# A change to a kernel

A Trainium2 kernel in raw Bass. Each change is traced through the code before it is run; then its result is given, and at the end why.

## The inputs

From the reference program:

~~~python
kernel_name = 'mk_gnn_resnorm_d4_gnn_r16_58fa3b'
~~~

The reference program's inputs, by name, type and shape:

~~~text
x: float32 [6250, 128]
src: int32 [100000]
dst: int32 [100000]
edge_weight: float32 [100000]
L0_gnn_W1: float32 [128, 128]
L0_gnn_b1: float32 [128]
L0_gnn_W2: float32 [128, 128]
L0_gnn_b2: float32 [128]
L0_gnn_W3: float32 [128, 128]
L0_gnn_b3: float32 [128]
L1_gnn_Wl: float32 [128, 128]
L1_gnn_bl: float32 [128]
L1_gnn_Wr: float32 [128, 128]
L1_gnn_br: float32 [128]
L1_gnn_We: float32 [1, 128]
L1_gnn_att: float32 [4, 32]
L1_gnn_bias: float32 [128]
L2_gnn_Wl1: float32 [128, 256]
L2_gnn_bl1: float32 [256]
L2_gnn_Wr1: float32 [128, 256]
L2_gnn_Wl2: float32 [256, 128]
L2_gnn_bl2: float32 [128]
L2_gnn_Wr2: float32 [256, 128]
L3_gnn_W1: float32 [128, 128]
L3_gnn_b1: float32 [128]
L3_gnn_W2: float32 [128, 128]
L3_gnn_b2: float32 [128]
~~~

## The kernel

This version passes the check below. Parts that the changes do not touch are left out, as marked.

~~~python
from contextlib import ExitStack
import concourse.bass as bass
from concourse import mybir
ALU = mybir.AluOpType
ACT = mybir.ActivationFunctionType
AX = mybir.AxisListType
F32 = mybir.dt.float32
I32 = mybir.dt.int32
U32 = mybir.dt.uint32
I16 = mybir.dt.int16
H16 = mybir.dt.float16
BF = mybir.dt.bfloat16
R32 = mybir.dt.float32r
P = 128
U = 8
RING = 4
# ... lines 17 to 26 stand in the diff
MOST = 7
# ... lines 28 to 33 stand in the diff
    E = src.shape[0]
    H, HC = gatt.shape
    TILES = -(-N // P)
    CT = TILES + 1
    NC = CT * P
    CHUNKS = -(-E // P)
    VISITS = -(-(CHUNKS + TILES - 1) // (U * RING)) * U * RING
    GROUPS = VISITS // U
    ROUNDS = GROUPS // RING
    VT = -(-VISITS // P)
    COLS = -(-E // (P * 16)) * 16
# ... lines 45 to 69 stand in the diff
            return ctx.enter_context(nc.sbuf_tensor(name, shape, dt))
        def pb(name, shape, dt=F32):
            return ctx.enter_context(nc.psum_tensor(name, shape, dt))
        def sem(name):
            return ctx.enter_context(nc.semaphore(name))
        def dram(name, shape, dt=F32):
            return nc.dram_tensor(name, shape, dt, kind="Internal").ap()
        tab = [dram(f"tab{k}", (NPAD, D)) for k in range(3)]
        edge_key = dram("edge_key", (CH2, P), I32)
# ... lines 79 to 89 stand in the diff
        iota_f = sb("iota_f", [P, P])
# ... lines 91 to 95 left out
        EXT = H + H + 1
        GW = D + EXT
        EXT0 = -(-TILES * GW // 64) * 64
        QB = 2 * 7 * P
        HP0 = CT * HPW // 2
# ... lines 101 to 107 stand in the diff
        work_at = -(-nc.sbuf_base // 32) * 32
        work = sb("work", [P, WORKW])
# ... lines 110 to 112 left out
        idxA = sb("idxA", [P, VP], I32)
        relA = sb("relA", [P, VP])
        wA = sb("wA", [P, VP])
        tiles_row = sb("tiles_row", [1, VP], I32)
        tvT = sb("tvT", [VT, P], I32)
# ... lines 118 to 127 left out
        stat = sb("stat", [P, 3, TILES])
# ... lines 129 to 139 stand in the diff
        s_pe = sem("s_pe")
        s_ev = [sem("s_ev0"), sem("s_ev1")]
# ... lines 142 to 150 left out
        s_coh = sem("s_coh")
# ... lines 152 to 167 stand in the diff
        s_used = sem("s_used")
# ... lines 169 to 177 left out
        s_turned = [sem(f"s_turned{j}") for j in range(TURNED)]
# ... lines 179 to 198 left out
        block = ctx.enter_context(nc.Block())
# ... lines 200 to 220 stand in the diff
        relR = Vf[:, 3 * VP:4 * VP].rearrange("p (g e) -> p g e", g=VT)
        othR = Vf[:, 4 * VP:5 * VP].rearrange("p (g e) -> p g e", g=VT)
        firsts = Vf[0:1, 5 * VP:5 * VP + COLS]
        cv, tv, tv128, tvc = [lst[:, 8 * k:8 * k + VT] for k in range(4)]
        cvi = lst[:, 32:32 + VT].bitcast(I32)
        workh = work[:, :].bitcast(H16)
        ohl = workh[:, 0:2 * P * U].rearrange("p (b n u) -> p b n u", b=2, u=U)
# ... lines 228 to 267 stand in the diff
        qbuf = [work[:, WIDEN + j * QB:WIDEN + (j + 1) * QB].rearrange("p (a t n) -> p a t n", a=2, n=P) for j in range(2)]
        halves = big[:, HALFAT:HALFAT + HALVES * SWEEPS[0] * P // 2].bitcast(H16).rearrange("p (j c) -> p j c", j=HALVES)
        turned = [a.bitcast(H16).rearrange("p (t c) -> p t c", c=P)
# ... lines 271 to 303 left out
        BT = 7
# ... lines 305 to 313 left out
        def staggered(first, second):
            names = []
# ... lines 316 to 323 stand in the diff
        ORDER += ["rows of keys", "rows of weights"] + [f"rows of scores {h}" for h in range(H)]
# ... lines 325 to 327 left out
        ORDER += [f"q {n}" for n in range(NB)] + [f"unmap 4 {n}" for n in range(NB)]
# ... lines 329 to 336 stand in the diff
        TABLES = ["x_l", "x3", "h3"]
# ... lines 338 to 349 left out
        FIRST = [sum(SWEEPS[:w]) for w in range(len(SWEEPS))]
# ... lines 351 to 357 left out
        def registers(engine, row, first, n, most):
            return nc.values_load_multi_w_load_instructions(
# ... lines 360 to 366 stand in the diff
            engine.dma_start(to[FULL:FULL + 1, 0:E - FULL * COLS],
# ... lines 368 to 374 stand in the diff
            sp.wait_ge(s_edges, EDGES)
            sp.wait_ge(s_tail, 16)
            sp.wait_ge(s_go, go("sources"))
            for to, of in ((edge_key, dst_far), (edge_oth, src_any), (edge_w, w_row)):
                sp.dma_start(to.rearrange("c e -> (c e)").rearrange("(p c) -> p c", c=COLS), of).then_inc(s_list, 16)
            sp.wait_ge(s_list, 48)
            with nc.allow_non_contiguous_dma(reason="the first key of each chunk"):
                sp.dma_start(firsts_i[:, 0:CH2], edge_key[:, 0:1].rearrange("c a -> a c")).then_inc(s_first, 16)
# ... lines 383 to 392 left out
            for k, b in enumerate((b1, b2, b3, sbl2, mb1, mb2, gbl, gbr, gbias, gWe.rearrange("a b -> (a b)"), gatt.rearrange("a b -> (a b)"))):
                sp.dma_start(brow[:, k, :], b.rearrange("(a f) -> a f", a=1).to_broadcast([P, D])).then_inc(s_w, 16)
            with nc.allow_non_contiguous_dma(reason="256 numbers, one to a partition"):
                sp.dma_start(bcol[:, :], sbl1.rearrange("(a f) -> f a", a=2)).then_inc(s_w, 16)
# ... lines 397 to 409 stand in the diff
                        m = strip_no(k, w, s)
# ... lines 411 to 418 stand in the diff
                    sp.wait_ge(s_up, up(name, n))
# ... lines 420 to 439 left out
            sp.wait_ge(s_go, go("nodes"))
            dense_strips(3)
            sp.wait_ge(s_pe, BATCH[f"q {NB - 1}"] + 1)
            dense_strips(4)
            rows_out("x3", X)
            def turned_tiles(r):
                for s in range(TILES):
# ... lines 447 to 453 stand in the diff
            turned_tiles(1)
# ... lines 455 to 458 left out
            sp.dma_start(out[(TILES - 1) * P:N, :], X[0:NODES_LAST, TILES - 1, :]).then_inc(s_out, 16)
            sp.wait_ge(s_out, 16 * (NB + 1))
        @block.gpsimd
        def _(pool):
            pool.memset(dst_far, FAR).then_inc(s_const, 1)
            pool.memset(src_far, FAR).then_inc(s_const, 1)
            pool.memset(w_row, 0.0).then_inc(s_const, 1)
            pool.wait_ge(s_const, 3)
            tail_row(pool, src_far, src, s_tail)
            pool.memset(X[:, TILES - 1, :], 0.0).then_inc(s_const, 1)
            pool.memset(ident[:, :], 0.0).then_inc(s_const, 1)
            pool.memset(ones[:, :], 1.0).then_inc(s_const, 1)
            pool.memset(zeros[:, :], 0.0).then_inc(s_const, 1)
            pool.memset(epsb[:, :], EPS).then_inc(s_const, 1)
            pool.iota(iota_i, pattern=[[1, P]], base=0, channel_multiplier=0).then_inc(s_const, 1)
# ... lines 474 to 494 stand in the diff
                    pool.sem_inc(s_pass, 1)
                    for u in range(U):
                        pool.indirect_dma_start(msg[:, j, u, :], None, tab[0][:, :],
                                                bass.IndirectOffsetOnAxis(ap=stage[:, j * U + u:j * U + u + 1].bitcast(U32), axis=0)).then_inc(s_gath[j], 16)
            def column_rows(r):
                pool.wait_ge(s_tab, stored(("x3", "h3")[r]))
                pool.wait_ge(s_pe, BATCH[f"unmap 4 {NB - 1}" if r == 0 else f"mean 0 {NB - 1}"] + 1)
# ... lines 502 to 507 left out
        def _(act):
# ... lines 509 to 524 left out
            def high(n, of, relu=False):
                tiles = slice(n * BT, (n + 1) * BT)
                act.activation(rows2[:, tiles, 0:D], of[:, tiles, :], ACT.Relu if relu else ACT.Copy).then_inc(s_hi, 1)
            def first(k, n):
                tiles = split_tiles(n)
                act.wait_ge(s_xcol[n], 16 * (tiles.stop - tiles.start) * (k - PASSES + 1))
                act.copy(parts[0][:, tiles, :], V[:, tiles, :]).then_inc(s_hi, 1)
            def middle(k, n):
                tiles = split_tiles(n)
# ... lines 534 to 541 left out
            def widen(k, w, s):
# ... lines 543 to 546 left out
                act.copy(wides[:, 2 * m % QUEUE, 0:SPLIT * P], halves[:, m % HALVES, 0:SPLIT * P]).then_inc(s_widea, 1)
# ... lines 548 to 554 left out
            batch_of = lambda buf, n: buf[:, n * BT:(n + 1) * BT, :]
# ... lines 556 to 573 stand in the diff
            for k in range(3):
# ... lines 575 to 625 left out
        @block.tensor
# ... lines 627 to 635 stand in the diff
                    pe.wait_ge(s_ev[b % 2], (b - 2) // 2 + 1)
            def quiet(name):
                for h in range(2):
                    pe.wait_ge(s_ev[h], (BATCH[name] + 1 - h) // 2)
            def turn(name, sources):
                b = BATCH[name]
                room(b)
                for i, m in enumerate(sources):
                    last = pe.transpose(pm[0:m.shape[1], b % 2, i * P:i * P + m.shape[0]], m, ident[0:m.shape[0], 0:m.shape[0]])
                last.then_inc(s_pe, 1)
# ... lines 646 to 650 left out
            def products(b, pairs):
                room(b)
                for i, ab in enumerate(pairs):
                    for n, (lhsT, rhs) in enumerate(ab):
                        last = pe.matmul(pm[:, b % 2, i * P:(i + 1) * P], lhsT, rhs, start=(n == 0), stop=(n == len(ab) - 1))
# ... lines 656 to 663 stand in the diff
            pe.matmul(pm[:, b % 2, 0:512], ones[0:1, :], firsts[:, 0:512], start=True, stop=True)
            pe.matmul(pm[:, b % 2, 512:COLS], ones[0:1, :], firsts[:, 512:COLS], start=True, stop=True).then_inc(s_pe, 1)
            pe.wait_ge(s_go, go("cvA"))
# ... lines 667 to 680 left out
            pe.wait_ge(s_go, go("counted columns"))
            room(b)
            for t in range(TILES):
                pe.matmul(pm[:, b % 2, t:t + 1], Q16[:, 0, t, :], cnt16[:, t:t + 1], start=True, stop=False)
                last = pe.matmul(pm[:, b % 2, t:t + 1], Q16[:, 1, t, :], cnt16[:, t + 1:t + 2], start=False, stop=True)
# ... lines 686 to 755 stand in the diff
                        m = strip_no(k, w, s)
                        if w == 0 and s % BT == 0:
                            pe.wait_ge(s_hp, split_no(k, s // BT) + 1)
                        for i in range(tiles):
# ... lines 760 to 769 left out
                            q, at = (2 * m, i) if i < SPLIT else (2 * m + 1, i - SPLIT)
# ... lines 771 to 799 left out
            with pe.Fori(0, ROUNDS) as i:
                for j in range(RING):
# ... lines 802 to 805 left out
                    tiles = registers(mybir.EngineType.PE, tiles_row, i * (RING * U) + j * U, U, TILES - 1)
# ... lines 807 to 885 left out
        def _(dve):
            n_chain = [0]
            n_go = [0]
            def link(ins):
                n_chain[0] += 1
                ins.then_inc(s_chain, 1)
                dve.wait_ge(s_chain, n_chain[0])
            def reached(name):
                n_go[0] += 1
                assert go(name) == n_go[0], name
                dve.sem_inc(s_go, 1)
# ... lines 897 to 905 left out
            def evac(name, of):
                b = BATCH[name]
                dve.wait_ge(s_pe, b + 1)
                of(pmv(b % 2))
                dve.sem_inc(s_ev[b % 2], 1)
            def evacs(name, of):
                for n in range(NB):
# ... lines 913 to 923 stand in the diff
            link(dve.tensor_scalar(col, dst_far, pcol[:, 0:1], float(NC - 1), ALU.add, ALU.min))
# ... lines 925 to 931 left out
            link(dve.tensor_copy(clo, part_i))
# ... lines 933 to 949 stand in the diff
            link(dve.tensor_tensor(firsts, firsts, chunk_no[0:1, :], ALU.add))
            reached("firsts A")
            b = BATCH["broadcast A"]
            dve.wait_ge(s_pe, b + 1)
# ... lines 954 to 956 left out
            dve.sem_inc(s_ev[b % 2], 1)
# ... lines 958 to 962 left out
            evac("tvA", lambda s: link(dve.tensor_copy(tvT[:, :], s[0:VT, 0, :])))
            reached("tvT A")
            wide8 = lambda a, first, n: a[:, first].rearrange("p (o u) -> p o u", o=1).to_broadcast([P, n, U])
            with dve.Fori(0, STEPS // 2) as i:
                for h in range(2):
                    first = bass.ds(i * (2 * U) + h * U, U)
# ... lines 969 to 1002 left out
            dve.sem_inc(s_ev[b % 2], 1)
            link(dve.reciprocal(degin[:, :], degin[:, :]))
            reached("degrees")
            evac("turn mW", lambda s: link(dve.tensor_copy(W[:, 13:15, :], s[:, 0:2, :])))
# ... lines 1007 to 1137 stand in the diff
                                           nn[:, :, n * BT:(n + 1) * BT].rearrange("p a (t o) -> p a t o", o=1).to_broadcast([P, 2, BT, P]), ALU.is_equal)
                link_q.then_inc(s_q, 1)
                n_q[0] += 1
            def second(k, n, of, floor=False):
                tiles = slice(n * BT, (n + 1) * BT)
                dve.wait_ge(s_hi, split_no(k, n) + 1)
                to, high = rows2[:, tiles, D:2 * D], rows2[:, tiles, 0:D]
# ... lines 1145 to 1149 left out
            def rest(k, n):
                tiles = split_tiles(n)
                dve.wait_ge(s_hi, split_no(k, n) + 1)
                dve.tensor_tensor(V[:, tiles, :], V[:, tiles, :], parts[0][:, tiles, :], ALU.subtract).then_inc(s_rest, 1)
            def low(k, n):
                tiles = split_tiles(n)
# ... lines 1156 to 1165 left out
            def widen(k, w, s):
                m, tiles = strip_no(k, w, s), SWEEPS[w]
# ... lines 1168 to 1196 left out
            def layer_norm(m, name, rows_of_batch=None):
                tiles = lambda a, n: a[:, n * BT:(n + 1) * BT]
                for n in range(NB):
# ... lines 1200 to 1204 left out
                    dve.sem_inc(s_mean, 1)
# ... lines 1206 to 1211 left out
                    arose(name, n)
# ... lines 1213 to 1219 stand in the diff
                    dve.sem_inc(s_src, 1)
# ... lines 1221 to 1256 left out
            with dve.Fori(0, ROUNDS) as i:
                for j in range(RING):
                    g8 = i * (RING * U)
                    at = i * (RING * 6) + 6 * j
# ... lines 1261 to 1495 left out
~~~

## The check

Each version is built for the chip and then run in the instruction-level simulator with its race detector on. The run must end, and the outputs must be finite and agree with the reference within bounds. A version can fail by a data race, a semaphore race, a deadlock, NaN or inf, wrong values, a read of memory that it has not written, or a refusal by the build. The simulator fills memory that was never written with NaN and refuses most reads of bytes that still belong to an earlier tile. The race detector takes semaphore waits and drains, with what follows from them, as order. Queue order serves between TensorE's matmuls and transposes, except in the row-tile case below; on another engine it does not order a compute instruction's write after an earlier compute instruction's read, whatever the distance. It also counts as data races, when nothing orders them, two engines on one PSUM bank and 32-partition quadrant, reads included; two matmuls from different row tiles of one tiling mode into one bank and quadrant; and two Pool instructions in which different Q7 cores both read or both write the same 16 partitions, the cores being counted from each operand's start partition. A wait on an engine's compute instruction covers its earlier compute instructions. Most reads of SBUF or PSUM bytes last written under another tensor's name are refused, padding included.

## Change 1, to the kernel above

~~~diff
--- before.py
+++ after.py
@@ -17,10 +17,6 @@
 EPS = 1e-5
 FAR = 1 << 20
 BIG = 1e30
-BU = 14
-SUPER = 4
-SLOTS = 15
-WSLOTS = SUPER * BU + 1
 HPW = 386
 SWEEPS = (13, 13, 12, 12)
 SPLIT = 6
@@ -28,6 +24,9 @@
 HALVES = 5
 QUEUE = 5
 TURNED = 3
+LANDING = 4
+BATCHED = 28
+WIDTH = 1024
 def build(nc, x, src, dst, edge_weight, W1, b1, W2, b2, W3, b3, gWl, gbl, gWr, gbr, gWe, gatt, gbias,
           sWl1, sbl1, sWr1, sWl2, sbl2, sWr2, mW1, mb1, mW2, mb2, out):
     N, D = x.shape
@@ -45,25 +44,16 @@
     EPAD = COLS * P
     CH2 = EPAD // P
     NPAD = TILES * P
-    BINS = TILES + 1
     NODES_LAST = N - (TILES - 1) * P
     TW = TILES * P
     VP = VT * P
     STEPS = COLS // U
     HALF = COLS // 2
-    BLOCKS = TILES * CT
-    BGROUPS = -(-(CH2 + BLOCKS - 1) // (BU * 2 * SUPER)) * 2 * SUPER
-    BVIS = BGROUPS * BU
-    SUPERS = BGROUPS // SUPER
-    SLABS = 7
-    SLAB = BVIS // SLABS
-    KT = 7
-    KW = CH2 // KT
-    WIN = WSLOTS * P
-    ADJ = BLOCKS + WSLOTS + BU
-    assert D == P and CH2 == COLS and CH2 >= CHUNKS and N + P - 1 <= NC and COLS <= 2048
-    assert SLAB * SLABS == BVIS and SLAB <= 512 and KW * KT == CH2 and KW <= P and STEPS % 2 == 0
-    assert sum(SWEEPS) == CT and SLOTS * P <= 2048 and BVIS - CH2 >= BLOCKS
+    DUMP = P * COLS
+    ROWQ = NC // 256
+    assert D == P and CH2 == COLS and CH2 >= CHUNKS and N + P - 1 <= NC and COLS <= WIDTH and STEPS % 2 == 0
+    assert ROWQ * 256 == NC and DUMP % 256 == 0 and NPAD < 8191 and NC <= 8192 and COLS <= 2048 and COLS % (BATCHED * LANDING) == 0
+    assert sum(SWEEPS) == CT
     ctx = ExitStack()
     with ctx:
         def sb(name, shape, dt=F32):
@@ -79,11 +69,10 @@
         edge_oth = dram("edge_oth", (CH2, P), I32)
         edge_w = dram("edge_w", (CH2, P))
         gathered = dram("gathered", (VISITS // U * P, U * D))
-        adj = dram("adj", (P, ADJ * P), H16)
+        cells = dram("cells", (DUMP + NPAD * NC, 1), H16)
+        adj = cells[DUMP:DUMP + NPAD * NC, :].rearrange("(n c) o -> n (c o)", c=NC)
         ident = sb("ident", [P, P])
-        identh = sb("identh", [P, P], BF)
         ones = sb("ones", [P, P])
-        lower = sb("lower", [P, P])
         zeros = sb("zeros", [P, P])
         epsb = sb("epsb", [P, 1])
         pcol = sb("pcol", [P, 2])
@@ -101,7 +90,7 @@
         T2AT = -(-HP0 // 64) * 64
         HALFAT = TILES * 2 * P
         WIDEN = QUEUE * MOST * P
-        BIGW = max(EXT0 + VISITS * EXT, 2 * TW, HALFAT + HALVES * SWEEPS[0] * P // 2, T2AT + CT * P // 2, WIN + P)
+        BIGW = max(EXT0 + VISITS * EXT, 2 * TW, HALFAT + HALVES * SWEEPS[0] * P // 2, T2AT + CT * P // 2)
         big_at = -(-nc.sbuf_base // 32) * 32
         big = sb("big", [P, BIGW])
         WORKW = max(CT * P + QB + 512, WIDEN + 2 * QB, 4 * U * P + RING * U * GW)
@@ -129,11 +118,9 @@
         nn = sb("nn", [P, 2, CT])
         nodei = sb("nodei", [P, CT], I32)
         cnt16 = sb("cnt16", [P, CT], H16)
-        run = sb("run", [P, BINS])
         banks = pb("banks", [P, 8, 512])
         ps = banks[:, 0:4, :].rearrange("p (h b) (u f) -> p h (b u) f", h=2, f=P)
         pm = banks[:, 4:8, :].rearrange("p (h b) n -> p h (b n)", h=2)
-        bh = [banks[:, 4 * h:4 * h + 4, :].rearrange("p b n -> p (b n)") for h in range(2)]
         s_const = sem("s_const")
         s_chain = sem("s_chain")
         s_go = sem("s_go")
@@ -152,16 +139,10 @@
         s_cmm = sem("s_cmm")
         s_cols = sem("s_cols")
         s_root = sem("s_root")
-        s_lane = sem("s_lane")
-        s_soh = sem("s_soh")
-        s_smm = sem("s_smm")
-        s_sorted = sem("s_sorted")
-        s_visits = sem("s_visits")
-        s_boh = sem("s_boh")
-        s_bmm = sem("s_bmm")
-        s_bev = sem("s_bev")
-        s_carried = sem("s_carried")
-        s_flush = sem("s_flush")
+        s_sort = sem("s_sort")
+        s_none = sem("s_none")
+        s_zero = sem("s_zero")
+        s_scat = [sem(f"s_scat{j}") for j in range(LANDING)]
         s_half = [sem(f"s_half{j}") for j in range(HALVES)]
         s_widea = sem("s_widea")
         s_wided = sem("s_wided")
@@ -200,21 +181,24 @@
         Zf, Vf = [t[:, :, :].rearrange("p t f -> p (t f)") for t in (Z, V)]
         Zi, Vi, bigi = Zf.bitcast(I32), Vf.bitcast(I32), big[:, :].bitcast(I32)
         half = lambda a, n: a.bitcast(H16)[:, 0:n]
-        hi_src, chi, clo, flagp = [half(big[:, k * HALF:(k + 1) * HALF], COLS) for k in range(4)]
-        lane16, pay1, pay2, chunk16 = [half(big[:, k * HALF:(k + 1) * HALF], COLS) for k in range(4, 8)]
-        at = 8 * HALF
+        chi, clo, flagp = [half(big[:, k * HALF:(k + 1) * HALF], COLS) for k in range(3)]
+        at = 4 * HALF
         iota8 = big[:, at:at + P * U // 2].bitcast(H16).rearrange("p (n u) -> p n u", u=U)
         at += P * U // 2
-        chunkf, chunk_no = big[:, at:at + COLS], big[:, at + COLS:at + 2 * COLS]
-        at += 2 * COLS
+        chunk_no = big[:, at:at + COLS]
+        at += COLS
         assert at <= TW
         dst_far, src_any, src_far = [bigi[:, TW + k * COLS:TW + (k + 1) * COLS] for k in range(3)]
         w_row = big[:, TW + 3 * COLS:TW + 4 * COLS]
+        cell_i = bigi[:, HALFAT:HALFAT + COLS]
+        count16 = half(big[:, HALFAT + COLS:HALFAT + COLS + HALF], COLS)
+        dump_i = bigi[:, HALFAT + 2 * COLS:HALFAT + 3 * COLS]
+        none16 = work[:, 2048:2048 + NC // 2].bitcast(H16)
         tz = [Zf[:, k * COLS:(k + 1) * COLS] for k in range(8)]
         tzi = [Zi[:, k * COLS:(k + 1) * COLS] for k in range(8)]
         iota_i = Zi[:, 7 * COLS:7 * COLS + P]
-        mask, cum, pos, onesw = tz[0:4]
-        cnt, base, tot = [Zf[:, 4 * COLS + 64 * k:4 * COLS + 64 * k + BINS] for k in range(3)]
+        keys = [Vf[:, k * WIDTH:(k + 1) * WIDTH] for k in range(2)]
+        same, onesw, alike, rowf = [Vf[:, 2 * WIDTH + 800 * k:2 * WIDTH + 800 * k + COLS + 1] for k in range(4)]
         firsts_i, upto, firsts_s = tzi[5][0:1, :], tz[6], tzi[6][0:1, :]
         rows = Vf[:, 0:3 * VP].rearrange("p (a g e) -> p g a e", a=3, g=VT)
         rowsi = Vi[:, 0:3 * VP].rearrange("p (a g e) -> p g a e", a=3, g=VT)
@@ -228,40 +212,6 @@
         ohh = workh[:, 2 * P * U:2 * P * U + 4 * CT * U].rearrange("p (b n u) -> p b n u", b=2, u=U)
         col_ps = banks[:, 0, 0:2 * CT]
         Q16 = Vf[:, 0:TILES * P].bitcast(H16).rearrange("p (a t n) -> p a t n", a=2, n=P)
-        lanes = workh[:, 0:2 * P * U].rearrange("p (b n u) -> p b n u", b=2, u=U)
-        scat = workh[:, 2 * P * U:6 * P * U].rearrange("p (b a n u) -> p b a n u", b=2, a=2, u=U)
-        chunks = Vf[:, 0:U * COLS].bitcast(H16).rearrange("p (b u c) -> p b u c", b=2, u=U)
-        sorted1, sorted2 = [banks[:, 2 * a:2 * a + 2, 0:HALF] for a in range(2)]
-        two = lambda a: a.rearrange("p (b c) -> p b c", b=2)
-        IOTAV = 4096
-        iota_v = work[:, IOTAV:IOTAV + BVIS // 2].bitcast(I16)
-        at = IOTAV + BVIS // 2
-        iotab = work[:, at:at + P * BU // 2].bitcast(H16).rearrange("p (n u) -> p n u", u=BU)
-        at += P * BU // 2
-        runs = work[:, at:at + 16]
-        runsi = runs.bitcast(I32)
-        at += 16
-        over_run, in_run = [half(work[:, at + k * HALF:at + (k + 1) * HALF], COLS) for k in range(2)]
-        at += 2 * HALF
-        lane_run = half(work[:, at:at + P // 2], P)
-        ones16 = half(work[:, at + P // 2:at + P], P)
-        keyc = work[:, at + P:at + P + KT]
-        at += P + 8
-        assert at <= WORKW and 2 * P * BU * 2 // 2 <= IOTAV and BVIS + 1 <= IOTAV
-        deltas = [Vf[:, k * KT * P // 2:(k + 1) * KT * P // 2].bitcast(BF if k == 0 else H16).rearrange("p (t f) -> p t f", f=P) for k in range(3)]
-        above = big[:, 0:KT * BVIS // 2].bitcast(H16).rearrange("p (t v) -> p t v", t=KT)
-        marks = Zf[:, 0:BVIS].bitcast(H16).rearrange("p (a v) -> p a v", a=2)
-        VC = 3 * KT * P // 2
-        trow = work[0:1, 0:BVIS + 1]
-        control_i = Vi[0:1, VC:VC + BGROUPS * (BU + 2)]
-        control = control_i.rearrange("p (g u) -> p g u", u=BU + 2)
-        starts = Zf[0:1, BVIS:BVIS + BGROUPS]
-        at = VC + BGROUPS * (BU + 2)
-        flush_i = Vi[0:1, at:at + SUPERS]
-        assert at + SUPERS <= CT * D
-        hots = workh[:, 0:2 * 2 * P * BU].rearrange("p (b a n u) -> p b a n u", b=2, a=2, u=BU)
-        win = big[:, 0:WIN + P].bitcast(H16)
-        carried = big[:, WIN + P:WIN + 2 * P].bitcast(H16).rearrange("p (b n) -> p b n", b=2)
         hp = big[:, 0:HP0].bitcast(BF).rearrange("p (t c) -> p t c", c=HPW)
         parts = [hp[:, :, a * D:(a + 1) * D] for a in range(3)]
         OC = V
@@ -316,8 +266,7 @@
             for n in range(NB + 1):
                 names += [f"{first} {n}"] * (n < NB) + [f"{second} {n - 1}"] * (n > 0)
             return names
-        ORDER = ["broadcast A", "tvA", "relA", "idxA", "weights", "degrees", "turn mW", "bins", "run", "sources"]
-        ORDER += [f"deltas {a}" for a in range(3)] + ["keys"] + [f"visits {q}" for q in range(SLABS)]
+        ORDER = ["broadcast A", "tvA", "relA", "idxA", "weights", "degrees", "turn mW"]
         for k in range(3):
             ORDER += staggered(f"unmap {k}", f"gcn {k}")
         ORDER += [f"{name} {n}" for name in ("turn X1", "x_l", "x_r") for n in range(NB)]
@@ -329,8 +278,8 @@
         for r in range(2):
             ORDER += staggered(f"turn mean {r}", f"mean {r}")
         BATCH = {name: n for n, name in enumerate(ORDER)}
-        GO = ["sources", "firsts A", "cvA", "tvT A", "rows A", "counted columns", "degrees", "counts", "runs", "run masks", "deltas",
-              "keys", "above", "controls", "carry sources", "carries", "largest", "shifted", "self shifted", "nodes"]
+        GO = ["sources", "cells", "firsts A", "cvA", "tvT A", "rows A", "counted columns", "degrees",
+              "carry sources", "carries", "largest", "shifted", "self shifted", "nodes"]
         def go(name):
             return GO.index(name) + 1
         UP = ["x1", "x_l", "x2", "x3", "h3", "x4"]
@@ -360,7 +309,8 @@
                 row[0:1, bass.ds(first, n)], engines=[engine], min_val=0, max_val=most,
                 skip_runtime_bounds_check_because="the row was made from sums that the shapes bound")[1]
         EDGES = 16 * 5
-        CONSTS = 17
+        CONSTS = 16
+        SETTLED = 16 * COLS // LANDING
         ADD0 = 4 * U
         FULL = E // COLS
         def tail_row(engine, to, of, s):
@@ -368,7 +318,6 @@
                              of[FULL * COLS:E].rearrange("(p c) -> p c", p=1)).then_inc(s, 16)
         @block.sync
         def _(sp):
-            sp.sem_inc(s_flush, 32)
             sp.wait_ge(s_const, 3)
             for to, of in ((dst_far, dst), (src_far, src), (w_row, edge_weight)):
                 sp.dma_start(to[0:FULL, :], of[0:FULL * COLS].rearrange("(p c) -> p c", c=COLS)).then_inc(s_edges, 16)
@@ -397,13 +346,8 @@
             sp.wait_ge(s_go, go("tvT A"))
             for g in range(VT):
                 sp.dma_start(tiles_row[0:1, g * P:(g + 1) * P], tvT[g:g + 1, :]).then_inc(s_tv, 16)
-            sp.wait_ge(s_go, go("controls"))
-            for m in range(SUPERS):
-                (to,) = registers(mybir.EngineType.SP, flush_i, m, 1, (ADJ - WSLOTS) * P)
-                sp.wait_ge(s_bev, (m + 1) * SUPER + 2)
-                sp.wait_ge(s_flush, 16 * (m + 2))
-                sp.dma_start(adj[:, bass.ds(to, WIN)], win[:, m % 2 * WIN:(m % 2 + 1) * WIN]).then_inc(s_flush, 16)
-            sp.wait_ge(s_flush, 16 * (SUPERS + 2))
+            for j in range(LANDING):
+                sp.wait_ge(s_scat[j], SETTLED)
             def dense_strips(k):
                 for w, tiles in enumerate(SWEEPS):
                     for s in range(TILES):
@@ -411,8 +355,8 @@
                         if m >= HALVES:
                             sp.wait_ge(s_widea, m - HALVES + 1)
                             sp.wait_ge(s_wided, m - HALVES + 1)
-                        c = s * NC + FIRST[w] * P
-                        sp.dma_start(halves[:, m % HALVES, 0:tiles * P], adj[:, c:c + tiles * P]).then_inc(s_half[m % HALVES], 16)
+                        c = FIRST[w] * P
+                        sp.dma_start(halves[:, m % HALVES, 0:tiles * P], adj[s * P:(s + 1) * P, c:c + tiles * P]).then_inc(s_half[m % HALVES], 16)
             def rows_out(name, buf):
                 k = TABLES.index(name)
                 for n in range(NB):
@@ -447,7 +391,7 @@
                     n = r * TILES + s
                     if n >= TURNED:
                         sp.wait_ge(s_bank, n - TURNED + 1)
-                    sp.dma_start_transpose(out=turned[n % TURNED], in_=adj[:, s * NC:(s + 1) * NC]).then_inc(s_turned[n % TURNED], 16)
+                    sp.dma_start_transpose(out=turned[n % TURNED], in_=adj[s * P:(s + 1) * P, :]).then_inc(s_turned[n % TURNED], 16)
             sp.wait_ge(s_pe, BATCH[f"unmap 4 {NB - 1}"] + 1)
             turned_tiles(0)
             rows_out("h3", Z)
@@ -474,21 +418,27 @@
             pool.iota(chunk_no, pattern=[[1, COLS]], base=0, channel_multiplier=0, allow_small_or_imprecise_dtypes=True).then_inc(s_const, 1)
             pool.iota(vcol_i[:, :], pattern=[[P, VT]], base=0, channel_multiplier=1).then_inc(s_const, 1)
             pool.iota(pcol[:, :], pattern=[[1, 2]], base=0, channel_multiplier=1, allow_small_or_imprecise_dtypes=True).then_inc(s_const, 1)
-            pool.iota(iota_v, pattern=[[1, BVIS]], base=1, channel_multiplier=0).then_inc(s_const, 1)
-            pool.wait_ge(s_const, 13)
+            pool.iota(dump_i, pattern=[[1, COLS]], base=0, channel_multiplier=COLS).then_inc(s_const, 1)
+            pool.memset(onesw, 1.0).then_inc(s_const, 1)
+            pool.wait_ge(s_const, 14)
             pool.affine_select(out=ident[:, :], in_=ident[:, :], compare_op=ALU.not_equal, fill=1.0, base=0,
                                pattern=[[-1, P]], channel_multiplier=1).then_inc(s_const, 1)
-            pool.wait_ge(s_const, 14)
-            pool.tensor_copy(identh[:, :], ident[:, :]).then_inc(s_const, 1)
+            pool.wait_ge(s_const, 15)
             pool.tensor_copy(identr[:, :], ident[:, :]).then_inc(s_const, 1)
-            pool.affine_select(out=lower[:, :], in_=ones[:, :], compare_op=ALU.is_ge, fill=0.0, base=-1,
-                               pattern=[[1, P]], channel_multiplier=-1).then_inc(s_const, 1)
             pool.wait_ge(s_go, go("cvA"))
             for g in range(VT):
                 for a, of in enumerate((edge_key, edge_oth, edge_w)):
                     to = rows if a == 2 else rowsi
                     pool.indirect_dma_start(to[:, g, a, :], None, of[:, :],
                                             bass.IndirectOffsetOnAxis(ap=cvi[:, g:g + 1].bitcast(U32), axis=0)).then_inc(s_rows, 16)
+            pool.wait_ge(s_go, go("cells"))
+            pool.wait_ge(s_zero, 16 * TILES)
+            for c in range(COLS):
+                b = c // BATCHED
+                if c % BATCHED == 0 and b >= 2:
+                    pool.wait_ge(s_scat[(b - 2) % LANDING], 16 * BATCHED * ((b - 2) // LANDING + 1))
+                pool.indirect_dma_start(cells[:, :], bass.IndirectOffsetOnAxis(ap=cell_i[:, c:c + 1].bitcast(U32), axis=0),
+                                        count16[:, c:c + 1], None).then_inc(s_scat[b % LANDING], 16)
             with pool.Fori(0, ROUNDS) as i:
                 for j in range(RING):
                     pool.wait_ge(s_staged, i * RING + (j + 1))
@@ -556,18 +506,10 @@
             act.wait_ge(s_const, 3)
             tail_row(act, dst_far, dst, s_edges)
             tail_row(act, w_row, edge_weight, s_edges)
+            act.wait_ge(s_none, 1)
+            for t in range(TILES):
+                act.dma_start(adj[t * P:(t + 1) * P, :], none16).then_inc(s_zero, 16)
             root("degrees", dinv[:, :])
-            act.wait_ge(s_go, go("controls"))
-            for g in range(BGROUPS):
-                (of,) = registers(mybir.EngineType.Activation, control_i, g * (BU + 2) + BU - 1, 1, (SLOTS - 1) * P)
-                (to,) = registers(mybir.EngineType.Activation, control_i, g * (BU + 2) + BU + 1, 1, 2 * WIN - SLOTS * P)
-                if g % SUPER == 0:
-                    act.wait_ge(s_flush, 16 * (g // SUPER + 1))
-                act.wait_ge(s_bmm, g + 3)
-                act.copy(carried[:, g % 2, :], bh[g % 2][:, bass.ds(of, P)]).then_inc(s_carried, 1)
-                act.wait_ge(s_bev, g + 2)
-                act.copy(win[:, bass.ds(to, SLOTS * P)], bh[g % 2][:, 0:SLOTS * P]).then_inc(s_bev, 1)
-            act.wait_ge(s_flush, 16 * (SUPERS + 2))
             for n in range(NB):
                 act.wait_ge(s_src, n + 1)
                 high(n, Z)
@@ -627,9 +569,6 @@
         def _(pe):
             pe.sem_inc(s_mm, RING)
             pe.sem_inc(s_cmm, 2)
-            pe.sem_inc(s_smm, 2)
-            pe.sem_inc(s_bmm, 2)
-            pe.sem_inc(s_bev, 2)
             pe.wait_ge(s_const, CONSTS)
             def room(b):
                 if b >= 2:
@@ -656,8 +595,6 @@
                 last.then_inc(s_pe, 1)
             def product(name, n, pairs_of):
                 products(BATCH[name], [pairs_of(t) for t in range(n * BT, (n + 1) * BT)])
-            def clear(out):
-                return pe.matmul(out, identh[:, :], win[:, 2 * WIN:2 * WIN + 1], start=True, stop=False, skip_group_check=True)
             b = BATCH["broadcast A"]
             pe.wait_ge(s_go, go("firsts A"))
             room(b)
@@ -686,70 +623,6 @@
             last.then_inc(s_pe, 1)
             pe.wait_ge(s_w, 16 * 23)
             turn("turn mW", [W[:, 13 + i, :] for i in range(2)])
-            b = BATCH["bins"]
-            pe.wait_ge(s_go, go("counts"))
-            room(b)
-            pe.matmul(pm[:, b % 2, 0:BINS], lower[:, :], cnt, start=True, stop=True)
-            pe.matmul(pm[:, b % 2, 512:512 + BINS], ones[:, :], cnt, start=True, stop=True).then_inc(s_pe, 1)
-            pe.wait_ge(s_go, go("runs"))
-            turn("run", [run[:, :]])
-            for c in range(4):
-                pe.matmul(banks[:, c, 0:HALF], zeros[:, :], chunk_no[:, 0:HALF], start=True, stop=False, skip_group_check=True)
-            with pe.Fori(0, STEPS // 2) as i:
-                for h in range(2):
-                    pe.wait_ge(s_soh, i * 2 + (h + 1))
-                    for u in range(U):
-                        for a in range(2):
-                            for c in range(2):
-                                last = pe.matmul(banks[:, 2 * a + c, 0:HALF], scat[:, h, a, :, u], chunks[:, h, u, c * HALF:(c + 1) * HALF],
-                                                 start=False, stop=False, skip_group_check=True)
-                    last.then_inc(s_smm, 1)
-            for c in range(4):
-                last = pe.matmul(banks[:, c, 0:1], zeros[:, :], zeros[:, 0:1], start=False, stop=True, skip_group_check=True)
-            last.then_inc(s_sorted, 1)
-            b = BATCH["sources"]
-            pe.wait_ge(s_go, go("run masks"))
-            room(b)
-            for c in range(2):
-                to = pm[:, b % 2, c * 512:c * 512 + HALF]
-                pe.matmul(to, ones16[0:BINS, :], over_run[0:BINS, c * HALF:(c + 1) * HALF], start=True, stop=False)
-                last = pe.matmul(to, lane_run[0:BINS, :], in_run[0:BINS, c * HALF:(c + 1) * HALF], start=False, stop=True)
-            last.then_inc(s_pe, 1)
-            pe.wait_ge(s_go, go("deltas"))
-            for a, d in enumerate((tz[4], tz[5], tz[6])):
-                turn(f"deltas {a}", [d[:, t * KW:(t + 1) * KW] for t in range(KT)])
-            pe.wait_ge(s_go, go("keys"))
-            turn("keys", [tz[3][0:1, t * KW:(t + 1) * KW] for t in range(KT)])
-            pe.wait_ge(s_go, go("above"))
-            for q in range(SLABS):
-                b = BATCH[f"visits {q}"]
-                room(b)
-                for to, of in ((pm[:, b % 2, 0:SLAB], (deltas[0], deltas[1])), (pm[:, b % 2, 512:512 + SLAB], (deltas[2],))):
-                    for a, d in enumerate(of):
-                        for t in range(KT):
-                            pe.matmul(to, d[0:KW, t, :], above[0:KW, t, q * SLAB:(q + 1) * SLAB],
-                                      start=(a == 0 and t == 0), stop=(a == len(of) - 1 and t == KT - 1))
-                for t in range(KT):
-                    last = pe.matmul(banks[0:1, b % 2, 0:SLAB], ones16[0:KW, 0:1], above[0:KW, t, q * SLAB:(q + 1) * SLAB],
-                                     start=(t == 0), stop=(t == KT - 1))
-                last.then_inc(s_pe, 1)
-            pe.wait_ge(s_go, go("controls"))
-            group = registers(mybir.EngineType.PE, control_i, 0, BU, (SLOTS - 1) * P)
-            for g in range(BGROUPS):
-                h = g % 2
-                pe.wait_ge(s_bev, g + 1)
-                pe.wait_ge(s_boh, g + 1)
-                for c in range(4):
-                    clear(bh[h][:, c * 512:c * 512 + 1])
-                for u in range(BU):
-                    last = pe.matmul(bh[h][:, bass.ds(group[u], P)], hots[:, h, 1, :, u], hots[:, h, 0, :, u], start=False, stop=False, skip_group_check=True)
-                if g + 1 < BGROUPS:
-                    group = registers(mybir.EngineType.PE, control_i, (g + 1) * (BU + 2), BU, (SLOTS - 1) * P)
-                if g:
-                    pe.wait_ge(s_carried, g)
-                    last = pe.matmul(bh[h][:, 0:P], identh[:, :], carried[:, (g - 1) % 2, :], start=False, stop=True, skip_group_check=True)
-                last.then_inc(s_bmm, 1)
-            pe.wait_ge(s_bev, BGROUPS + 2)
             def dense(k, first):
                 for w, tiles in enumerate(SWEEPS):
                     for s in range(TILES):
@@ -913,11 +786,11 @@
                     evac(f"{name} {n}", lambda s: of(n, s))
             batch_of = lambda buf, n: buf[:, n * BT:(n + 1) * BT, :]
             dve.sem_inc(s_add, ADD0)
+            dve.memset(work[:, 2048:2048 + NC // 2], 0.0).then_inc(s_none, 1)
             dve.wait_ge(s_const, CONSTS)
             link(dve.tensor_copy(iota_f[:, :], iota_i))
             link(dve.tensor_copy(vcol[:, :], vcol_i[:, :]))
             link(dve.tensor_copy(iota8, iota_f[:, :].rearrange("p (n o) -> p n o", o=1).to_broadcast([P, P, U])))
-            link(dve.tensor_copy(iotab, iota_f[:, :].rearrange("p (n o) -> p n o", o=1).to_broadcast([P, P, BU])))
             dve.wait_ge(s_edges, EDGES)
             dve.wait_ge(s_tail, 16)
             col, coli, part_i, part_f, slo_i = tz[0], tzi[1], tzi[2], tz[3], tzi[4]
@@ -933,17 +806,45 @@
             link(dve.memset(part_f[:, 0:1], 1.0))
             link(dve.tensor_tensor(part_f[:, 1:COLS], col[:, 1:COLS], col[:, 0:COLS - 1], ALU.not_equal))
             link(dve.tensor_scalar(flagp, part_f, pcol[:, 1:2], None, ALU.mult))
-            link(dve.tensor_scalar(part_i, coli, 3, None, ALU.logical_shift_right))
-            link(dve.tensor_copy(pay1, part_i))
-            link(dve.tensor_scalar(part_i, coli, 7, None, ALU.bitwise_and))
+            link(dve.tensor_scalar(src_far, src_far, 8191, None, ALU.min))
+            link(dve.tensor_scalar(part_f, col, float(1 << 17), None, ALU.add))
+            link(dve.tensor_copy(part_i, part_f))
+            link(dve.tensor_scalar(part_i, part_i, 13, None, ALU.logical_shift_left))
+            link(dve.tensor_tensor(keys[0][:, 0:COLS].bitcast(I32), part_i, src_far, ALU.bitwise_or))
+            link(dve.memset(keys[0][:, COLS:WIDTH], BIG))
+            def exchange(of, to, k, mirrored):
+                a, b = [t.rearrange("p (n h k) -> p n h k", h=2, k=k) for t in (of, to)]
+                turn = slice(None, None, -1) if mirrored else slice(None)
+                dve.tensor_tensor(b[:, :, 0, :], a[:, :, 0, :], a[:, :, 1, turn], ALU.min).then_inc(s_sort, 1)
+                dve.tensor_tensor(b[:, :, 1, turn], a[:, :, 0, :], a[:, :, 1, turn], ALU.max).then_inc(s_sort, 1)
+            step = 0
+            for merge in range(WIDTH.bit_length() - 1):
+                for level in range(merge, -1, -1):
+                    dve.wait_ge(s_sort, 2 * step)
+                    exchange(keys[step % 2], keys[1 - step % 2], 1 << level, level == merge)
+                    step += 1
+            dve.wait_ge(s_sort, 2 * step)
+            ordered = keys[step % 2]
+            in_order = ordered.bitcast(I32)[:, 0:COLS]
+            link(dve.memset(same, 0.0))
+            link(dve.tensor_tensor(same[:, 1:COLS], ordered[:, 1:COLS], ordered[:, 0:COLS - 1], ALU.is_equal))
+            link(dve.tensor_tensor_scan(alike[:, 0:COLS][:, ::-1], same[:, 1:COLS + 1][:, ::-1], onesw[:, 0:COLS], 0.0, ALU.mult, ALU.add))
+            link(dve.tensor_copy(count16, alike[:, 0:COLS]))
+            link(dve.tensor_scalar(part_i, in_order, 8191, None, ALU.bitwise_and))
             link(dve.tensor_copy(part_f, part_i))
-            link(dve.tensor_scalar(slo_i, src_far, P - 1, None, ALU.bitwise_and))
-            link(dve.tensor_copy(col, slo_i))
-            link(dve.scalar_tensor_tensor(out=pay2, in0=part_f, scalar=float(P), in1=col, op0=ALU.mult, op1=ALU.add))
-            link(dve.tensor_scalar(part_i, src_far, 7, None, ALU.logical_shift_right))
-            link(dve.tensor_copy(part_f, part_i))
-            link(dve.tensor_scalar(hi_src, part_f, float(BINS - 1), None, ALU.min))
-            link(dve.tensor_copy(chunk16, chunk_no))
+            link(dve.scalar_tensor_tensor(out=same[:, 0:COLS], in0=part_f, scalar=float(NPAD) - 0.5, in1=same[:, 0:COLS], op0=ALU.is_gt, op1=ALU.max))
+            link(dve.tensor_scalar(part_i, in_order, 21, None, ALU.logical_shift_right))
+            link(dve.tensor_scalar(part_i, part_i, 31, None, ALU.bitwise_and))
+            link(dve.tensor_copy(rowf[:, 0:COLS], part_i))
+            link(dve.scalar_tensor_tensor(out=part_f, in0=part_f, scalar=float(ROWQ), in1=rowf[:, 0:COLS], op0=ALU.mult, op1=ALU.add))
+            link(dve.tensor_scalar(part_f, part_f, float(DUMP // 256), None, ALU.add))
+            link(dve.tensor_copy(slo_i, part_f))
+            link(dve.tensor_scalar(slo_i, slo_i, 8, None, ALU.logical_shift_left))
+            link(dve.tensor_scalar(part_i, in_order, 13, None, ALU.logical_shift_right))
+            link(dve.tensor_scalar(part_i, part_i, 255, None, ALU.bitwise_and))
+            link(dve.tensor_tensor(cell_i, slo_i, part_i, ALU.bitwise_or))
+            link(dve.copy_predicated(cell_i, same[:, 0:COLS].bitcast(I32), dump_i))
+            reached("cells")
             dve.wait_ge(s_first, 16)
             link(dve.tensor_scalar(firsts_s, firsts_i, 7, None, ALU.logical_shift_right))
             link(dve.tensor_copy(firsts, firsts_s))
@@ -1007,131 +908,6 @@
             dve.wait_ge(s_root, 1)
             link(dve.reciprocal(dinv[:, :], dinv[:, :]))
             link(dve.tensor_tensor(dinv2[:, :], dinv[:, :], dinv[:, :], ALU.mult))
-            for k in range(BINS):
-                link(dve.tensor_scalar(mask, hi_src, iota_f[:, k:k + 1], 0.0, ALU.is_equal, ALU.add, accum_out=cnt[:, k:k + 1]))
-            reached("counts")
-            link(dve.memset(pos, 0.0))
-            link(dve.memset(onesw, 1.0))
-            b = BATCH["bins"]
-            dve.wait_ge(s_pe, b + 1)
-            link(dve.tensor_copy(tot, pm[:, b % 2, 512:512 + BINS]))
-            link(dve.tensor_tensor_scan(run[:, :], ones[:, 0:BINS], tot, 0.0, ALU.mult, ALU.add))
-            link(dve.tensor_tensor(run[:, :], run[:, :], tot, ALU.subtract))
-            link(dve.scalar_tensor_tensor(out=base, in0=run[:, :], scalar=-1.0, in1=pm[:, b % 2, 0:BINS], op0=ALU.add, op1=ALU.add))
-            dve.sem_inc(s_ev[b % 2], 1)
-            reached("runs")
-            for k in range(BINS):
-                link(dve.tensor_scalar(mask, hi_src, iota_f[:, k:k + 1], None, ALU.is_equal))
-                link(dve.tensor_tensor_scan(cum, onesw, mask, base[:, k:k + 1], ALU.mult, ALU.add))
-                link(dve.copy_predicated(pos, mask.bitcast(I32), cum))
-            link(dve.tensor_copy(tzi[4], pos))
-            link(dve.tensor_scalar(tzi[5], tzi[4], P - 1, None, ALU.bitwise_and))
-            link(dve.tensor_copy(lane16, tzi[5]))
-            link(dve.tensor_scalar(tzi[5], tzi[4], 7, None, ALU.logical_shift_right))
-            link(dve.tensor_copy(chunkf, tzi[5]))
-            def row_of_run(s):
-                link(dve.tensor_copy(runs[0:BINS, 0:1], s[0:BINS, 0, 0:1]))
-            evac("run", row_of_run)
-            link(dve.tensor_copy(runsi[0:BINS, 1:2], runs[0:BINS, 0:1]))
-            link(dve.tensor_scalar(runsi[0:BINS, 2:3], runsi[0:BINS, 1:2], 7, None, ALU.logical_shift_right))
-            link(dve.tensor_scalar(runsi[0:BINS, 3:4], runsi[0:BINS, 1:2], P - 1, None, ALU.bitwise_and))
-            link(dve.tensor_copy(runs[0:BINS, 4:6], runsi[0:BINS, 2:4]))
-            link(dve.tensor_scalar(over_run[0:BINS, :], chunk16[0:BINS, :], runs[0:BINS, 4:5], None, ALU.is_gt))
-            link(dve.tensor_scalar(in_run[0:BINS, :], chunk16[0:BINS, :], runs[0:BINS, 4:5], None, ALU.is_equal))
-            link(dve.tensor_scalar(lane_run[0:BINS, :], iota_f[0:BINS, :], runs[0:BINS, 5:6], None, ALU.is_ge))
-            link(dve.memset(ones16, 1.0))
-            with dve.Fori(0, STEPS // 2) as i:
-                for h in range(2):
-                    first = bass.ds(i * (2 * U) + h * U, U)
-                    dve.wait_ge(s_smm, i * 2 + (h + 1))
-                    dve.tensor_tensor(lanes[:, h, :, :], iota8, wide8(lane16, first, P), ALU.is_equal).then_inc(s_lane, 1)
-                    for u in range(U):
-                        dve.tensor_scalar(chunks[:, h, u, :], chunk16, chunkf[:, bass.ds(i * (2 * U) + (h * U + u), 1)], None, ALU.is_equal)
-                    dve.wait_ge(s_lane, i * 2 + (h + 1))
-                    dve.tensor_tensor(scat[:, h, 0, :, :], lanes[:, h, :, :], wide8(pay1, first, P), ALU.mult)
-                    dve.tensor_tensor(scat[:, h, 1, :, :], lanes[:, h, :, :], wide8(pay2, first, P), ALU.mult).then_inc(s_soh, 1)
-            dve.wait_ge(s_sorted, 1)
-            reached("run masks")
-            link(dve.tensor_copy(two(tzi[0]), sorted2))
-            link(dve.tensor_scalar(tzi[1], tzi[0], 7, None, ALU.logical_shift_right))
-            link(dve.tensor_scalar(tzi[2], tzi[0], P - 1, None, ALU.bitwise_and))
-            link(dve.tensor_copy(tz[3], tzi[1]))
-            link(dve.tensor_copy(tz[7], tzi[2]))
-            link(dve.scalar_tensor_tensor(out=two(tz[0]), in0=sorted1, scalar=8.0, in1=two(tz[3]), op0=ALU.mult, op1=ALU.add))
-            b = BATCH["sources"]
-            dve.wait_ge(s_pe, b + 1)
-            of_run = pm[:, b % 2, :].rearrange("p (b c) -> p b c", b=2)[:, :, 0:HALF]
-            link(dve.scalar_tensor_tensor(out=two(tz[0]), in0=of_run, scalar=float(NC), in1=two(tz[0]), op0=ALU.mult, op1=ALU.add))
-            dve.sem_inc(s_ev[b % 2], 1)
-            link(dve.tensor_scalar(tz[0], tz[0], -float(NC), None, ALU.add))
-            link(dve.tensor_copy(tz[1][:, 0:1], tz[0][:, 0:1]))
-            link(dve.tensor_tensor(tz[1][:, 1:COLS], tz[0][:, 1:COLS], tz[0][:, 0:COLS - 1], ALU.subtract))
-            link(dve.tensor_scalar(tzi[2], tz[1], 1024.0, None, ALU.add))
-            link(dve.tensor_scalar(tzi[3], tzi[2], 11, None, ALU.logical_shift_right))
-            link(dve.tensor_copy(tz[4], tzi[3]))
-            link(dve.tensor_scalar(tz[4], tz[4], 2048.0, None, ALU.mult))
-            link(dve.tensor_scalar(tzi[3], tzi[2], 2047, None, ALU.bitwise_and))
-            link(dve.tensor_copy(tz[5], tzi[3]))
-            link(dve.tensor_scalar(tz[5], tz[5], float(P - 1024), None, ALU.add))
-            link(dve.tensor_copy(tz[6][:, 0:1], tz[7][:, 0:1]))
-            link(dve.tensor_tensor(tz[6][:, 1:COLS], tz[7][:, 1:COLS], tz[7][:, 0:COLS - 1], ALU.subtract))
-            reached("deltas")
-            link(dve.tensor_copy(tzi[2][0:1, :], tz[0][0:1, :]))
-            link(dve.tensor_scalar(tzi[2][0:1, :], tzi[2][0:1, :], 7, None, ALU.logical_shift_right))
-            link(dve.tensor_copy(tz[3][0:1, :], tzi[2][0:1, :]))
-            link(dve.tensor_tensor(tz[3][0:1, :], tz[3][0:1, :], chunk_no[0:1, :], ALU.add))
-            link(dve.memset(tz[3][0:1, 0:1], 0.0))
-            reached("keys")
-            for a in range(3):
-                evac(f"deltas {a}", lambda s: link(dve.tensor_copy(deltas[a][0:KW, :, :], s[0:KW, :, :])))
-            evac("keys", lambda s: link(dve.tensor_copy(keyc[0:KW, :], s[0:KW, :, 0])))
-            for t in range(KT):
-                last = dve.tensor_scalar(above[0:KW, t, :], iota_v[0:KW, :], keyc[0:KW, t:t + 1], None, ALU.is_gt)
-            link(last)
-            reached("above")
-            link(dve.memset(trow[:, 0:1], 0.0))
-            for q in range(SLABS):
-                b = BATCH[f"visits {q}"]
-                v = slice(q * SLAB, (q + 1) * SLAB)
-                rel = tz[7][:, 0:SLAB]
-                dve.wait_ge(s_pe, b + 1)
-                link(dve.scalar_tensor_tensor(out=rel, in0=iota_v[:, v], scalar=-float(P), in1=pm[:, b % 2, 0:SLAB], op0=ALU.mult, op1=ALU.add))
-                dve.tensor_scalar(marks[:, 0, v], rel, -1.0, 1000.0, ALU.max, ALU.min)
-                dve.tensor_copy(marks[:, 1, v], pm[:, b % 2, 512:512 + SLAB])
-                link(dve.tensor_tensor(trow[:, 1 + q * SLAB:1 + (q + 1) * SLAB], iota_v[0:1, v], banks[0:1, b % 2, 0:SLAB], ALU.subtract))
-                dve.sem_inc(s_ev[b % 2], 1)
-            firsts_of = trow[:, 0:BVIS].rearrange("p (g u) -> p g u", u=BU)[:, :, 0]
-            tops = trow[:, 0:BVIS].rearrange("p (s m) -> p s m", m=BU * SUPER)[:, :, 0]
-            slots = control[:, :, 0:BU]
-            link(dve.tensor_tensor(slots, trow[:, 1:BVIS + 1].rearrange("p (g u) -> p g u", u=BU),
-                                   firsts_of.rearrange("p (g o) -> p g o", o=1).to_broadcast([1, BGROUPS, BU]), ALU.subtract))
-            link(dve.tensor_scalar(slots, slots, 7, None, ALU.logical_shift_left))
-            link(dve.tensor_tensor(starts.rearrange("p (s m) -> p s m", m=SUPER), firsts_of.rearrange("p (s m) -> p s m", m=SUPER),
-                                   tops.rearrange("p (s o) -> p s o", o=1).to_broadcast([1, SUPERS, SUPER]), ALU.subtract))
-            link(dve.tensor_scalar(starts, starts, float(P), None, ALU.mult))
-            odd = starts.rearrange("p (a m) -> p a m", m=2 * SUPER)[:, :, SUPER:2 * SUPER]
-            link(dve.tensor_scalar(odd, odd, float(WIN), None, ALU.add))
-            for a in range(2):
-                link(dve.tensor_copy(control[:, :, BU + a], starts))
-            by_super = control_i.rearrange("p (s m) -> p s m", m=SUPER * (BU + 2))[:, :, BU]
-            moved = Zf[0:1, BVIS + BGROUPS:BVIS + BGROUPS + SUPERS]
-            link(dve.tensor_tensor(moved[:, 1:SUPERS], tops[:, 1:SUPERS], tops[:, 0:SUPERS - 1], ALU.subtract))
-            link(dve.tensor_scalar(moved[:, 1:SUPERS], moved[:, 1:SUPERS], float(P), None, ALU.mult))
-            link(dve.tensor_scalar(moved[:, 2:SUPERS:2], moved[:, 2:SUPERS:2], float(WIN), None, ALU.add))
-            link(dve.memset(moved[:, 0:1], float(2 * WIN)))
-            link(dve.tensor_copy(by_super, moved))
-            link(dve.tensor_scalar(moved, tops, float(P), None, ALU.mult))
-            link(dve.tensor_copy(flush_i, moved))
-            link(dve.memset(big[:, 0:WIN + P // 2], 0.0))
-            for h in range(2):
-                link(dve.memset(bh[h], 0.0))
-            reached("controls")
-            for g in range(BGROUPS):
-                dve.wait_ge(s_bmm, g + 1)
-                seen = marks[:, :, g * BU:(g + 1) * BU]
-                dve.tensor_tensor(hots[:, g % 2, :, :, :], iotab.rearrange("p (o n) u -> p o n u", o=1).to_broadcast([P, 2, P, BU]),
-                                  seen.rearrange("p a (o u) -> p a o u", o=1).to_broadcast([P, 2, P, BU]), ALU.is_equal).then_inc(s_boh, 1)
-            dve.wait_ge(s_bmm, BGROUPS + 2)
             n_q = [0]
             def fill(n):
                 link_q = dve.tensor_tensor(qbuf[n_q[0] % 2], iota_f[:, :].rearrange("p (a t n) -> p a t n", a=1, t=1).to_broadcast([P, 2, BT, P]),
@@ -1213,7 +989,6 @@
             dve.wait_ge(s_xin, 32)
             dve.wait_ge(s_tv, 16 * VT)
             dve.wait_ge(s_w, 16 * 23)
-            dve.wait_ge(s_flush, 16 * (SUPERS + 2))
             for n in range(NB + 1):
                 if n < NB:
                     link(dve.tensor_tensor(batch_of(Z, n), batch_of(X, n), wide(dinv[:, n * BT:(n + 1) * BT]), ALU.mult))
~~~

### Trace

1. Hunks in order.
- Constants: BU, SUPER, SLOTS and WSLOTS go. LANDING=4, BATCHED=28 and WIDTH=1024 come.
- Shapes: bins, blocks and slabs go. DUMP and ROWQ come, with new asserts.
- Buffers: DRAM `cells` holds a dump area, then `adj` row by row. `identh`, `lower`, `run` and `bh` go, and BIGW loses one term.
- Semaphores: ten go. `s_sort`, `s_none`, `s_zero` and four `s_scat` come.
- Views: big is repacked. `cell_i`, `count16` and `dump_i` start at HALFAT, `none16` is in work, and the sort arrays are in Vf.
- ORDER loses 14 batches; GO gains "cells" and loses the sort marks. CONSTS is 16.
- SP: the flushes go, it waits for the scatters, and strips and transposes read the new layout.
- Pool: `dump_i` and `onesw` come, `iota_v`, `identh` and `lower` go, and COLS scatters are added.
- Act: TILES zeroing DMAs come and the window copies go.
- PE: sort, slab and group matmuls go.
- DVE: a row sort and cell arithmetic come; the old binning and its flush wait go.

2. Shapes. SWEEPS sums to 50, so CT=50, TILES=49, NC=6400, NPAD=6272 and ROWQ=25. COLS is a multiple of 16, and the old KW*7 split with the new `COLS % 112 == 0` allow 784. Then DUMP=100352=392*256, COLS<=1024, and STEPS=98 is even. Every assert holds at that size.

3. CONSTS. Pool issues 3 far fills, then X, ident, ones, zeros, epsb, iota_i, chunk_no, vcol and pcol, which makes 12. `dump_i` makes 13 and `onesw` 14, matching `pool.wait_ge(s_const, 14)`. The affine_select is 15 and identr 16. The count agrees.

4. Key packing. `part_f` = col+2^17 is at most 137471. Shifted left by 13 it stays below 2^31, and src clipped to 8191 fills the low 13 bits. The bit patterns lie from 0x40000000 to below 0x44000000: positive normal floats whose order is the integer order. Shifts and OR are raw-bit operations, exact per the Trainium skill's page on DVE scalar operands and raw-bit mode. BIG=1e30 exceeds every key, so the pads finish at columns 784..1023.

5. Sort. Merge 0 is a mirrored k=1 exchange. Merge 1 is mirrored k=2, pairing 0 with 3 and 1 with 2, then k=1. Merge 9 starts at k=512. The total is 55 steps. In a mirrored exchange the min goes to half 0 at i and the max to half 1 at k-1-i, the positions read. Could step s overwrite keys still being read? `dve.wait_ge(s_sort, 2 * step)` precedes it and covers both instructions of every earlier step. After 55 steps the result is in keys[1]. The two instructions of one step write disjoint halves. The reversed slices are step -1 patterns, which the Vector mode rules admit; whether the builder's slicing takes them is not printed.

6. Run lengths. `same[c]` is 1 where key c equals key c-1, and same[COLS] is 0. The scan walks backwards: alike[c] = same[c+1]*alike[c+1] + 1. A pair at 10,11 gives alike[11]=1 and alike[10]=2. Column 10 keeps its cell and column 11 has same=1, so it goes to the dump. A lone key writes 1. The fp16 counts are at most 784, hence exact.

7. Cell index. `>> 21` gives 512 + col//256, and `& 31` leaves col//256, at most 24. src*25 + row + 392 stays far below 2^24, so fp32 is exact. The shift by 8 and OR with `col & 255` give DUMP + src*6400 + col. The largest is about 40 million, above 2^24, but only raw-bit operations produce it. The predicated copy brings in `dump_i`, at most 100351. Could it round cells that it leaves alone? The predicate is zero there and nothing is written.

8. Duplicates across partitions. The Trainium skill's DMA page requires unique scatter indices within one DMA, and in-flight writes to one cell would also lose counts. Column keys are dst+p. The chunk and `not_equal` machinery uses dst in order, so partition p+1 has dst no smaller and col at least one larger. Two partitions never meet in a cell. Padding has src=8191, above NPAD-0.5, so it goes to p*COLS+c, one slot each. Closed on sorted dst.

9. Scatter semaphores. There are 28 batches of 28. Batch 2 waits s_scat[0]>=448 and batch 3 waits s_scat[1]>=448. Batch 6 waits s_scat[0]>=896, which only batches 0 and 4 can reach, since batch 8 has not been issued. Batch 27 waits on batch 25, s_scat[1]>=16*28*7=3136. SETTLED is 16*784//4=3136. Every wait needs all increments issued so far on that semaphore, so partial completions cannot satisfy it.

10. Zeroing. DVE memsets work words 2048..5247 and increments s_none once. Act waits for it and sends 49 DMAs of [128,6400] fp16. Pool waits s_zero>=784, the full total, before any scatter. Every adj cell is written before SP reads it, and SP waits for all four s_scat. The dump area is never read.

11. Does anything write work 2048..5247 while those DMAs read? `ohl` takes words 0..1023 and `ohh` 1024..1823. `wides` ends at 4480 and is filled after s_half, which follows SETTLED, hence Pool's s_zero wait. `qbuf[0]` begins at 4480 and overlaps words 4480..5247. `fill` is DVE work, and the removed flush wait covered nothing for it now. If its first call follows widening of pass 0, s_half orders it. The call sites are left out, so nothing printed shows an early fill. This remains a residual risk.

12. `cell_i` 12544..13327, `count16` to 13719, `dump_i` 14112..14895: BIGW is at least 12544+4160=16704. `rows2` is not printed in full; the reserved 2*TILES*P words end at HALFAT. `halves` overwrites these indices only after SP's s_scat waits. T2AT words may reach 12863, but the line that ties them to a buffer is left out.

13. Vf. The arrays end at 5233, below 6400. Pool row gathers write Vf 0..2687 after go("cvA"), which DVE reaches after the linked cell arithmetic. `onesw` is covered by CONSTS before DVE reads it. `firsts` overlaps `rowf`, on DVE with links between. `src_far` is clipped in place, while SP's lists read dst_far, src_any and w_row.

14. Batches and PSUM. Removing 14 entries preserves parity, and each removed PE batch has its DVE evacuation removed too. Dense PE work waits s_hp; on the printed code `second` is DVE work behind the evacuation of "turn mW". GO order matches DVE order: sources, cells, firsts A. No waits on the removed semaphores remain in the printed lines.

15. Layout. The old strip offset s*NC + FIRST[w]*P with partition src%128 becomes row s*P+p with column FIRST[w]*P. The values are the same, and the transposes keep [128,6400].

16. Forecast: no certain fault appears. The riskiest access is the many scatters in flight into `cells`, closed by distinct indices and `pool.wait_ge(s_scat[(b - 2) % LANDING], ...)`. The remaining exposures are a detector that takes whole-tensor scatter footprints and the unseen first `fill`, both races. A pass is likelier.

Verdict before the run: it passes the check (chance of passing: 70 in 100).

### Result

The version passed the check. It also gave the right result on a Trainium2 chip.

## Why change 1 passed

A near version failed with a semaphore race:

~~~text
SemaphoreRace: Pool (I-3720) waits for semaphore $122 s_scat0 >= 16, which can be met by Pool (I-3528) (incremented it to 16) and also by Pool (I-3696) (incremented it to 128): on hardware the wait may pass after either.
~~~

From that version to this one:

~~~diff
--- before.py
+++ after.py
@@ -25,6 +25,6 @@
 QUEUE = 5
 TURNED = 3
-LANDING = 8
-AHEAD = 64
+LANDING = 4
+BATCHED = 28
 WIDTH = 1024
 def build(nc, x, src, dst, edge_weight, W1, b1, W2, b2, W3, b3, gWl, gbl, gWr, gbr, gWe, gatt, gbias,
@@ -53,5 +53,5 @@
     ROWQ = NC // 256
     assert D == P and CH2 == COLS and CH2 >= CHUNKS and N + P - 1 <= NC and COLS <= WIDTH and STEPS % 2 == 0
-    assert ROWQ * 256 == NC and DUMP % 256 == 0 and NPAD < 8191 and NC <= 8192 and COLS <= 2048
+    assert ROWQ * 256 == NC and DUMP % 256 == 0 and NPAD < 8191 and NC <= 8192 and COLS <= 2048 and COLS % (BATCHED * LANDING) == 0
     assert sum(SWEEPS) == CT
     ctx = ExitStack()
@@ -311,5 +311,5 @@
         EDGES = 16 * 5
         CONSTS = 16
-        SETTLED = [16 * -(-(COLS - j) // LANDING) for j in range(LANDING)]
+        SETTLED = 16 * COLS // LANDING
         ADD0 = 4 * U
         FULL = E // COLS
@@ -348,5 +348,5 @@
                 sp.dma_start(tiles_row[0:1, g * P:(g + 1) * P], tvT[g:g + 1, :]).then_inc(s_tv, 16)
             for j in range(LANDING):
-                sp.wait_ge(s_scat[j], SETTLED[j])
+                sp.wait_ge(s_scat[j], SETTLED)
             def dense_strips(k):
                 for w, tiles in enumerate(SWEEPS):
@@ -435,8 +435,9 @@
             pool.wait_ge(s_zero, 16 * TILES)
             for c in range(COLS):
-                if c >= AHEAD and c % LANDING == 0:
-                    pool.wait_ge(s_scat[0], 16 * ((c - AHEAD) // LANDING + 1))
+                b = c // BATCHED
+                if c % BATCHED == 0 and b >= 2:
+                    pool.wait_ge(s_scat[(b - 2) % LANDING], 16 * BATCHED * ((b - 2) // LANDING + 1))
                 pool.indirect_dma_start(cells[:, :], bass.IndirectOffsetOnAxis(ap=cell_i[:, c:c + 1].bitcast(U32), axis=0),
-                                        count16[:, c:c + 1], None).then_inc(s_scat[c % LANDING], 16)
+                                        count16[:, c:c + 1], None).then_inc(s_scat[b % LANDING], 16)
             with pool.Fori(0, ROUNDS) as i:
                 for j in range(RING):
~~~

The easiest place to break is Pool's throttle on the scatters. Many DMAs in flight share one semaphore there. The Trainium skill's DMA page says each of up to 16 SDMA engines posts its own +1. A partial count therefore does not tell which DMA has landed, and later DMAs can fill an earlier one's count.

The near version deals its scatters over 8 semaphores one by one (`c % LANDING`). At c=64 it waits for `s_scat[0]` >= 16. Columns 0, 8, ..., 56 have then been issued on it, eight DMAs worth 128. The message says the wait can be met by the instruction that raised it to 16 or by the one that raised it to 128. Those are likely columns 0 and 56.

In the passing version, 28 consecutive columns share a semaphore, and the wait comes at a batch boundary:
`pool.wait_ge(s_scat[(b - 2) % LANDING], 16 * BATCHED * ((b - 2) // LANDING + 1))`.
Before batch 6 this asks for 896. Only batches 0 and 4 have used that semaphore, giving 2 * 448 = 896. The next user, batch 8, is not issued yet. Each such wait asks for everything issued on its semaphore, so only full completion meets it.

The rule comes from the message and the skill page; the counts come from the code.

The trace in hindsight. The forecast was right. Step 9 decided it: its 448, 896 and 3136 recount correctly, and it gives the property that the near version lacks. Step 8 adds the distinct indices, but rests on sorted dst, which no printed line states.



COLS=784 in step 2, used in steps 4, 6, 7, 9, 12 and 13, follows from the printed `COLS = -(-E // (P * 16)) * 16` with E=100000; the printed asserts alone allow it but do not fix it. The step 9 argument holds for any count the asserts admit. Steps 11 and 12 rested on left-out call sites and lines. The clean simulator run settles for the checker the doubts about the first `fill`, the reversed slices and the scatter footprints. The chip run shows a right result, not that every ordering is safe.

To carry over. When a change throttles many in-flight DMAs by counting on shared semaphores, check at each wait that the value equals everything issued so far on that semaphore, or that each increment left out is ordered after those it counts; if more has been issued without that order, a partial count can meet the wait.
